# A change to a kernel

A Trainium2 kernel in raw Bass. Each change is traced through the code before it is run; then its result is given, and at the end why.

## The inputs

From the reference program:

~~~python
kernel_name = 'mk_decoder_postln_d1_seqx_r4_2d93b8'
~~~

The reference program's inputs, by name, type and shape:

~~~text
x: float32 [4, 1024, 256]
ctx_1024: float32 [4, 64, 256]
mask_1x1xSxS2_bk1: bool [1, 1, 1024, 64]
L0_attn_Wq: float32 [256, 256]
L0_attn_bq: float32 [256]
L0_attn_Wk: float32 [256, 256]
L0_attn_bk: float32 [256]
L0_attn_Wv: float32 [256, 256]
L0_attn_bv: float32 [256]
L0_attn_Wo: float32 [256, 256]
L0_attn_bo: float32 [256]
L0_xattn_w_q: float32 [256, 256]
L0_xattn_w_k: float32 [256, 256]
L0_xattn_w_v: float32 [256, 256]
L0_xattn_w_o: float32 [256, 256]
L0_ffn_w_gate: float32 [1024, 256]
L0_ffn_w_up: float32 [1024, 256]
L0_ffn_w_down: float32 [256, 1024]
~~~

## The kernel

This version passes the check below. Parts that the changes do not touch are left out, as marked.

~~~python
from contextlib import ExitStack
import concourse.bass as bass
from concourse import mybir
F32 = mybir.dt.float32
BF16 = mybir.dt.bfloat16
U8 = mybir.dt.uint8
ALU = mybir.AluOpType
ACT = mybir.ActivationFunctionType
AX = mybir.AxisListType
P = 128
BANK = 512
NBANK = 8
EPS = 1e-5
QMIN = 1e-5
QMAX = 127.0
ROUND = 1.5 * 2.0 ** 23
NEG = -1e30
OFF = -2.0 ** 100
# ... lines 19 to 29 stand in the diff
BIAS_AT = 16
class Signal:
    def __init__(self, sem, setup, per):
        self.sem, self.setup, self.per = sem, setup, per
    def at(self, b, n):
        return n if b is None else b * self.per + (self.setup + n)
# ... lines 36 to 42 stand in the diff
        self.beside = [u for u in units if u.beside]
        self.units, self.made = [u for u in units if not u.beside], 0
        self.find = {(u.kind, u.idx): u for u in units}
        for u in self.beside + self.units:
# ... lines 47 to 58 stand in the diff
            self.count[u.taker] += 1
            u.taken = self.count[u.taker]
def decoder_layer(nc, x, ctx, mask, Wq, bq, Wk, bk, Wv, bv, Wo, bo, Xq, Xk, Xv, Xo, Wgate, Wup, Wdown, out):
    NB, T, C = x.shape
# ... lines 63 to 65 left out
    F = Wgate.shape[0]
    TB, CC, FC = T // P, C // P, F // P
    HG = 4
    NG = H // HG
    HC = P // D
    QC = T // BANK
    TH = BANK // P
# ... lines 73 to 75 left out
    SCALE = float(D) ** -0.5
    WCOUNT = 1.0 / (F * C)
    SLOTS = 4
    assert P % D == 0 and T % BANK == 0 and 2 * TK == P and SH % 32 == 0 and C == 2 * P
    pieces = [(t, e, h) for e in range(CC) for t in range(2) for h in range(QC)]
    NP = len(pieces)
    assert NP == CC * SLOTS
    def projected(beside):
        return ([Unit("xT", (c, h), "dve", beside=beside) for h in range(QC) for c in range(CC)]
                + [Unit("kq", n, "dve", beside=beside) for n in range(NP)])
    def ctx_units():
        return [Unit("ctxT", 0, "act")] + [Unit("k2", e, "dve") for e in range(CC)] + [Unit("v2", 0, "dve")]
    def prologue_units():
        units = projected(False) + [Unit("v", t, "dve") for t in range(TB)]
        units += [Unit("xwT", n, "act") for n in range(4)] + ctx_units() + [Unit("maskT", 0, "act")]
        units += [Unit("wsum", 0, "dve")] + [Unit("wT", (n, d), "act") for n in range(2) for d in range(CC)]
        return units + [Unit("wdT", o, "act") for o in range(CC)]
    LAG_T, LAG_D = 2, 3
    def batch_units(following):
        units = projected(True) if following else []
        for h in range(QC):
            units += [Unit("yT", (c, h), "act") for c in range(CC)]
            units += [Unit("o", t, "dve") for t in range(h * TH, (h + 1) * TH)]
        v_units = [Unit("v", t, "dve") for t in range(TB)] if following else []
        def queries(h):
            return [Unit("x1T", (c, h), "act") for c in range(CC)] + [Unit("q2", (e, h), "act") for e in range(CC)]
        def maxima(h):
            return [Unit("max2", (t, e), "dve") for t in range(h * TH, (h + 1) * TH) for e in range(CC)]
        units += v_units[:TH] + queries(0) + v_units[TH:TH + 2] + maxima(0) + v_units[TH + 2:] + queries(1)
        units += [Unit("max2T", 0, "dve")]
        for p, m in zip(range(H // 2), maxima(1)):
            units += [Unit("score2", (p, 0), "act"), m]
        units += [Unit("max2T", 1, "dve")]
        pv2 = [(g, h) for h in range(QC) for g in range(NG)]
        for n, (g, h) in enumerate(pv2):
            units += [Unit("pv2", (g, h), "act")]
            units += [Unit("turn2", pv2[n - 1], "dve")] if n else []
            if (g, h) == (0, 1):
                units += [Unit("y2T", (c, 0), "act") for c in range(CC)] + [Unit("o2", t, "dve") for t in range(TH)]
            scores = {(0, 0): (0,), (1, 0): (1,), (2, 0): (2,), (3, 0): (3,), (0, 1): (4, 5), (1, 1): (6, 7)}
            units += [Unit("score2", (p, 1), "act") for p in scores.get((g, h), ())]
        units += [Unit("turn2", pv2[-1], "dve")]
        units += [Unit("y2T", (c, 1), "act") for c in range(CC)] + [Unit("o2", t, "dve") for t in range(TH, TB)]
        units += [Unit("xqT", (c, 0), "act") for c in range(CC)]
        for t in range(TB + LAG_D):
            if t == TH:
                units += [Unit("xqT", (c, 1), "act") for c in range(CC)]
# ... lines 123 to 133 stand in the diff
    steps = []
    for g in range(NG):
        for c in range(QC):
            kbs = (c + 1) * BANK // P
            for kb in range(kbs):
                off = max(0, kb * P - c * BANK)
                steps.append((g, c, kb, off, kb * P >= c * BANK, kb == 0, kb == kbs - 1))
    NS = len(steps)
    SPG = NS // NG
    ends = [n for n, s in enumerate(steps) if s[6]]
    diag_count = [sum(s[4] for s in steps[:n + 1]) for n in range(NS)]
    max_units = []
    for qb in range(TB):
        w = (qb + 1) * P
        if w <= BANK:
            n = 1 if BANK // w == 3 else BANK // w
            max_units += [(qb, 0, w, list(range(h, min(h + n, HG))), True) for h in range(0, HG, n)]
        else:
            for h in range(HG):
                max_units += [(qb, 0, BANK, [h], False), (qb, BANK, w - BANK, [h], True)]
# ... lines 154 to 183 stand in the diff
    bank_turns(final)
    x_v = x.rearrange("b (t p) c -> b p t c", p=P)
    out_v = out.rearrange("b (t p) c -> b p t c", p=P)
    scratch = nc.dram_tensor("parts_dram", [2, 3, C, T], BF16).ap()
    with ExitStack() as st:
# ... lines 189 to 192 left out
        gateT, upT = sb("gateT", [P, CC, F], BF16), sb("upT", [P, CC, F], BF16)
# ... lines 194 to 196 left out
        ident, ident_h = sb("ident", [P, P]), sb("ident_h", [P, P], BF16)
# ... lines 198 to 204 left out
        round_c, unround_c = sb("round_c", [P, 1]), sb("unround_c", [P, 1])
# ... lines 206 to 217 left out
        probs = sb("probs", [P, 3, HG, BANK])
        o_sb = sb("o_sb", [P, 2, BANK])
# ... lines 220 to 229 left out
        amax2, qs2, dq_d = sb("amax2", [P, TB]), sb("qs2", [P, TB]), sb("dq_d", [P, TB])
        some_parts = sb("some_parts", [P, 2, 3, BANK], BF16)
        region = sb("region", [P, 2 * CC * T])
        CT = CC * T
        probs_f = probs[:].rearrange("p s h q -> p (s h q)")
        def view(at, n, dt=F32):
            v = probs_f[:, at:at + n]
            return v.bitcast(dt) if dt != F32 else v
        x_next = region[:, 0:CT].rearrange("p (t c) -> p t c", t=TB)
        full = region[:, CT:CT + 2 * BANK].rearrange("p (n q) -> p n q", n=2)
        rests = region[:, CT + 2 * BANK:CT + 4 * BANK].rearrange("p (n q) -> p n q", n=2)
        part_n = 3 * BANK // 2
        parts = [some_parts[:, n, :, :] for n in range(2)]
        parts += [region[:, n * part_n:(n + 1) * part_n].bitcast(BF16).rearrange("p (i q) -> p i q", i=3) for n in range(2)]
        turned = region[:, CT:2 * CT].rearrange("p (c t) -> p c t", c=CC)
        q2T = region[:, 0:CT].rearrange("p (c t) -> p c t", c=CC)
        q2h = view(4 * F, CT // 2, BF16).rearrange("p (c t) -> p c t", c=CC)
# ... lines 247 to 256 stand in the diff
        tern = [view(n * F, CT // 2, BF16) for n in (2, 3, 0)]
        mask_h = shift2T[:, 0:TB * TK]
        mask_raw = shift2T[:, TB * TK:TB * TK * 3 // 2].bitcast(U8)
        ps = st.enter_context(nc.psum_tensor("ps", [P, NBANK, BANK], F32))
        def bank_h(k):
            return ps[:, k, :].bitcast(BF16)
        def sem(name, setup=0, per=0):
            return Signal(st.enter_context(nc.semaphore(name)), setup, per)
# ... lines 265 to 282 left out
        unit_ready = sem("unit_ready", prologue.made, whole.made)
        act_taken = sem("act_taken", prologue.count["act"], whole.count["act"])
        dve_taken = sem("dve_taken", prologue.count["dve"], whole.count["dve"])
# ... lines 286 to 290 left out
        stack_loaded = [sem(f"stack_loaded{e}", 0, 16 * 2 * len(Q_PART)) for e in range(CC)]
        max_scores = sem("max_scores", 0, NM * NG)
        max_taken = sem("max_taken", 0, NM * NG)
# ... lines 294 to 296 left out
        scores_ready = sem("scores_ready", 0, 2 * NS)
        probs_ready = sem("probs_ready", 0, 2 * NS)
        probs_masked = sem("probs_masked", 0, diag_count[-1])
        mask_begun = st.enter_context(nc.semaphore("mask_begun"))
        pv_done = sem("pv_done", 0, NS)
        o_copied = sem("o_copied", 0, NG * QC)
        o_turned = sem("o_turned", 0, NG * QC)
        rden_ready = sem("rden_ready", 0, 2 * NG * QC)
        y_ready = sem("y_ready", 0, NG * QC)
        aggregate_begun = st.enter_context(nc.semaphore("aggregate_begun"))
        stats_made = sem("stats_made", 0, 3 * QC)
        stats_ready = sem("stats_ready", 0, 3 * QC)
        veps_ready = sem("veps_ready", 0, 3 * QC)
        rstd_ready = sem("rstd_ready", 0, 3 * QC)
        normed = sem("normed", 0, 3 * TB)
        dve_small = sem("dve_small", 0, 2 * QC + 2 * TB)
        x_scaled = sem("x_scaled", 0, QC)
# ... lines 314 to 323 stand in the diff
        def _(sp):
            def store_parts(bt, e):
                for n, (t, e_n, h) in enumerate(pieces):
                    if e_n == e:
                        sp.wait_ge(low_ready.sem, low_ready.at(bt, n + 1))
                        sp.dma_start(scratch[t, :, e * P:(e + 1) * P, h * BANK:(h + 1) * BANK].rearrange("i p q -> p i q"),
                                     parts[n % SLOTS]).then_inc(part_stored[n % SLOTS].sem, 16)
            def load_stacks(b, bt, e):
                for m in range(SLOTS):
# ... lines 333 to 339 stand in the diff
                                     ).then_inc(stack_loaded[e].sem, 16)
            def load_shift(bt, g):
                sp.wait_ge(shift_turned.sem, shift_turned.at(bt, g + 1))
                row = q_stack[SH:SH + 1, g * HG:(g + 1) * HG, :].rearrange("o h (t i q) -> o i (h t) q", i=HG, q=P // HG)
                for i in range(HG):
                    sp.dma_start(row[:, i], shiftT[i * 32:(i + 1) * 32, :]).then_inc(shift_loaded.sem, 16)
            sp.dma_start(y[:], x_v[0]).then_inc(first_loaded.sem, 16)
            for dst, src in ((wk, Wk), (wq, Wq)):
                sp.dma_start(dst[:], src.rearrange("(c p) n -> p c n", p=P)).then_inc(kq_loaded.sem, 16)
            for dst, src in ((bq_c, bq), (bk_c, bk)):
                sp.dma_start(dst[:], src.rearrange("(c p) -> p c", p=P),
                             allow_slow_non_contiguous=True).then_inc(kq_loaded.sem, 16)
            sp.dma_start(wv[:], Wv.rearrange("(c p) n -> p c n", p=P)).then_inc(v_loaded.sem, 16)
            sp.dma_start(bv_b[:], bv.partition_broadcast(P)).then_inc(v_loaded.sem, 16)
            for dst, src in zip(xraw, (Xq, Xk, Xv, Xo)):
                sp.dma_start(dst.rearrange("p (c n) -> p c n", c=CC),
                             src.rearrange("(c p) n -> p c n", p=P)).then_inc(xw_loaded.sem, 16)
            for r in range(2):
                sp.dma_start(ctx_t[r * TK:(r + 1) * TK, :], ctx[0]).then_inc(ctx_loaded.sem, 16)
            sp.dma_start(mask_raw.rearrange("p (t k) -> p t k", k=TK),
                         mask[0, 0].rearrange("(t p) k -> p t k", p=P)).then_inc(xw_loaded.sem, 16)
            sp.dma_start(bo_b[:], bo.partition_broadcast(P)).then_inc(wo_loaded.sem, 16)
            sp.dma_start(wo[:], Wo.rearrange("(c p) n -> p c n", p=P)).then_inc(wo_loaded.sem, 16)
            for dst, src in zip(raw, (Wgate, Wup, Wdown)):
                sp.dma_start(dst.rearrange("p (c n) -> p c n", n=src.shape[1]),
# ... lines 365 to 370 left out
            sp.wait_ge(tern_ready.sem, 3)
            sp.sem_inc(stored.sem, stored.setup)
            def batch(b, plan, following):
                if following:
                    sp.dma_start(x_next, x_v[b + 1]).then_inc(x_loaded.sem, 16)
                sp.wait_ge(stored.sem, stored.at(b, 0))
                sp.dma_start(xt[:], x_v[b]).then_inc(res_loaded.sem, 16)
                for g in range(EARLY, NG):
                    load_shift(b, g)
                if following:
# ... lines 381 to 384 left out
                    sp.wait_ge(unit_ready.sem, unit_ready.at(b, plan.find["yT", (0, 0)].ready))
                    for r in range(2):
                        sp.dma_start(ctx_t[r * TK:(r + 1) * TK, :], ctx[b + 1]).then_inc(ctx_loaded.sem, 16)
# ... lines 388 to 390 left out
                sp.wait_ge(normed.sem, normed.at(b, 3 * TB))
                sp.dma_start(out_v[b], xt[:]).then_inc(stored.sem, 16)
# ... lines 393 to 395 left out
            sp.wait_ge(stored.sem, (NB + 1) * stored.per)
# ... lines 397 to 453 left out
        def _(pe):
            def turn(u, src):
                c, h = u.idx
                for i in range(TH):
                    mm = pe.transpose(ps[:, u.bank, i * P:(i + 1) * P], src[:, h * TH + i, c * P:(c + 1) * P], ident[:])
                return mm
# ... lines 460 to 469 left out
            def make(b, bt, plan, u):
                kind, k, find = u.kind, u.bank, plan.find
# ... lines 472 to 481 left out
                elif kind == "kq":
# ... lines 483 to 485 left out
                    pe.wait_ge(dve_taken.sem, dve_taken.at(b, find["xT", (CC - 1, h)].taken))
# ... lines 487 to 491 left out
                elif kind == "ctxT":
                    pe.wait_ge(ctx_loaded.sem, ctx_loaded.at(bt, 32))
                    for d in range(CC):
                        mm = pe.transpose(ps[:, k, d * P:(d + 1) * P], ctx_t[:, d * P:(d + 1) * P], ident[:])
                elif kind == "k2":
                    pe.wait_ge(act_taken.sem, act_taken.at(b, find["ctxT", 0].taken))
# ... lines 498 to 531 left out
                elif kind == "yT":
                    pe.wait_ge(y_ready.sem, y_ready.at(b, NG * QC))
                    mm = turn(u, y)
                elif kind == "o":
                    pe.wait_ge(act_taken.sem, act_taken.at(b, find["yT", (CC - 1, u.idx // TH)].taken))
# ... lines 537 to 540 left out
                elif kind == "q2":
                    pe.wait_ge(act_taken.sem, act_taken.at(b, find["x1T", (CC - 1, u.idx[1])].taken))
                    mm = project(k, xw[0], turned, *u.idx)
                elif kind == "max2":
                    t, e = u.idx
                    pe.wait_ge(act_taken.sem, act_taken.at(b, find["q2", (e, t // TH)].taken))
# ... lines 547 to 550 left out
                elif kind == "max2T":
                    h = u.idx
                    pe.wait_ge(dve_taken.sem, dve_taken.at(b, find["max2", ((h + 1) * TH - 1, CC - 1)].taken))
                    for i in range(TH):
                        mm = pe.transpose(bank_h(k)[0:H, i * P:(i + 1) * P], shift2[:, h * TH + i, :], ident_h[:])
                elif kind == "score2":
                    p, h = u.idx
                    pe.wait_ge(dve_taken.sem, dve_taken.at(b, find["max2T", h].taken))
                    e, i = 2 * p // HC, 2 * p % HC
                    q = slice(h * BANK, (h + 1) * BANK)
# ... lines 561 to 566 left out
                elif kind == "pv2":
                    g, h = u.idx
                    pe.wait_ge(act_taken.sem, act_taken.at(b, find["score2", (2 * g + 1, h)].taken))
# ... lines 570 to 573 left out
                elif kind == "turn2":
                    n = pv2_order.index(u.idx)
                    pe.wait_ge(act_taken.sem, act_taken.at(b, find["pv2", u.idx].taken))
                    for i in range(TH):
                        mm = pe.transpose(ps[:, k, i * P:(i + 1) * P], o_sb[:, n % 2, i * P:(i + 1) * P], ident[:])
                elif kind == "y2T":
                    pe.wait_ge(dve_taken.sem, dve_taken.at(b, find["turn2", (NG - 1, u.idx[1])].taken))
                    mm = turn(u, y)
                elif kind == "o2":
                    pe.wait_ge(act_taken.sem, act_taken.at(b, find["y2T", (CC - 1, u.idx // TH)].taken))
# ... lines 584 to 592 stand in the diff
                    for f in range(F // BANK):
                        for d in range(CC):
# ... lines 595 to 604 stand in the diff
                                       start=(f == 0), stop=(f == FC - 1))
# ... lines 606 to 624 stand in the diff
                        pe.wait_ge(max_taken.sem, n - SETUP_MAX_BANKS + 1)
                    bank = NBANK - SETUP_MAX_BANKS + n % SETUP_MAX_BANKS
                for j, hl in enumerate(heads):
                    h = g * HG + hl
                    mm = pe.matmul(ps[:, bank, j * w:(j + 1) * w], q_stack[0:KR, h, qb * P:(qb + 1) * P],
                                   k_stack[0:KR, h, k0:k0 + w], start=True, stop=not diag)
                    if diag:
                        mm = pe.matmul(ps[:, bank, (j + 1) * w - P:(j + 1) * w], ident_h[:], causal[:],
                                       start=False, stop=True)
                mm.then_inc(max_scores.sem, 1)
            def scores(b, n, pair):
                g, c, kb, off, diag, first, last = steps[n]
# ... lines 637 to 639 left out
                for i in range(2):
                    h = g * HG + 2 * pair + i
                    mm = pe.matmul(ps[:, 2 * pair + i, 0:BANK - off], k_stack[0:SH + 1, h, kb * P:(kb + 1) * P],
                                   q_stack[0:SH + 1, h, c * BANK + off:(c + 1) * BANK], start=True, stop=True)
                mm.then_inc(scores_ready.sem, 1)
            def outputs(b, n):
                g, c, kb, off, diag, first, last = steps[n]
# ... lines 647 to 649 left out
                if first and g > 0:
                    pe.wait_ge(y_ready.sem, y_ready.at(b, (g - 1) * QC + c + 1))
                for i in range(HG):
                    mm = pe.matmul(ps[DV * i:DV * (i + 1), 4 + c, off:BANK], v_aug[:, kb, g * HG + i, :],
                                   probs[:, n % 3, i, 0:BANK - off], start=first, stop=last)
                mm.then_inc(pv_done.sem, 1)
            def attention(b, plan):
                pe.wait_ge(act_taken.sem, act_taken.at(b, 0))
                pe.wait_ge(dve_taken.sem, dve_taken.at(b, 0))
                for n in range(NS + 3):
# ... lines 660 to 666 stand in the diff
                            g = n // SPG
                            pe.wait_ge(shift_loaded.sem, shift_loaded.at(b, 16 * HG * (g + 1)))
                        some(1)
                        scores(b, n, 0)
                        some(1)
                        scores(b, n, 1)
                        some(1)
# ... lines 674 to 679 stand in the diff
                        pe.wait_ge(o_copied.sem, o_copied.at(b, m + 1))
                        for i in range(TH):
                            mm = pe.transpose(ps[:, 4 + c, i * P:(i + 1) * P], o_sb[:, m % 2, i * P:(i + 1) * P], ident[:])
                        mm.then_inc(o_turned.sem, 1)
                    if plan.beside and n < NS:
                        for u in pre_work[n]:
                            side_free(b, plan, u)
                            make(b, b + 1, plan, u)
            pe.wait_ge(pool_ready.sem, 2)
            for u in prologue.units:
                if u.kind == "xwT" and u.idx == 0:
                    pe.wait_ge(consts_ready.sem, 1)
                make(None, 0, prologue, u)
# ... lines 693 to 706 stand in the diff
        @block.scalar
        def _(act):
            def take(b, bt, plan, u):
                act.wait_ge(unit_ready.sem, unit_ready.at(b, u.ready))
                kind, k, find = u.kind, u.bank, plan.find
                if kind in ("yT", "x1T", "y2T"):
                    c, h = u.idx
                    ins = act.activation(turned[:, c, h * BANK:(h + 1) * BANK], ps[:, k, :], ACT.Copy)
                elif kind == "ctxT":
                    ins = act.activation(ctxT[:].rearrange("p d k -> p (d k)"), ps[:, k, 0:CC * P], ACT.Copy)
                elif kind == "xwT":
                    ins = act.activation(xw[u.idx][:].rearrange("p d e -> p (d e)"), ps[:, k, :], ACT.Copy)
                elif kind == "maskT":
                    ins = act.activation(maskT[:], bank_h(k)[0:TK, :], ACT.Copy)
                elif kind == "wT":
                    n, d = u.idx
                    ins = act.activation((gateT, upT)[n][:, d, :], bank_h(k), ACT.Copy)
                elif kind == "wdT":
                    ins = act.activation(downT[:, :, u.idx * P:(u.idx + 1) * P],
                                         bank_h(k).rearrange("p (f o) -> p f o", f=FC), ACT.Copy)
                elif kind == "q2":
                    e, h = u.idx
                    if bt is not None and u.idx == (0, 0):
                        for sig in part_stored:
                            act.wait_ge(sig.sem, sig.at(bt, sig.per))
                    for dst in (q2h, q2T):
                        ins = act.activation(dst[:, e, h * BANK:(h + 1) * BANK], ps[:, k, :], ACT.Copy, scale=SCALE)
                elif kind == "score2":
                    p, h = u.idx
                    if h > 0:
                        act.wait_ge(unit_ready.sem, unit_ready.at(b, find["pv2", (p // 2, h - 1)].ready))
                    ins = act.activation(p2[:, p, :], ps[:, k, :], ACT.Exp)
                elif kind == "pv2":
                    n = pv2_order.index(u.idx)
                    if n >= 2:
                        act.wait_ge(unit_ready.sem, unit_ready.at(b, find["turn2", pv2_order[n - 2]].ready))
# ... lines 743 to 749 stand in the diff
                    if u.idx % TH == 0:
                        act.wait_ge(dq_ready.sem, dq_ready.at(b, u.idx // TH + 1))
                    ins = act.activation(gated[:, u.idx % 2, :], ps[:, k:k + 2, :].rearrange("p n f -> p (n f)"),
                                         ACT.Silu, scale=dq_g[:, u.idx:u.idx + 1])
# ... lines 754 to 794 stand in the diff
                        g, c, kb, off, diag, first, last = steps[n]
                        for pair in range(2):
                            act.wait_ge(scores_ready.sem, scores_ready.at(b, 2 * n + pair + 1))
                            if n >= 3 and pair == 0:
                                act.wait_ge(pv_done.sem, pv_done.at(b, n - 2))
                            act.activation(probs[:, n % 3, 2 * pair:2 * pair + 2, 0:BANK - off],
                                           ps[:, 2 * pair:2 * pair + 2, 0:BANK - off], ACT.Exp
                                           ).then_inc(probs_ready.sem, 1)
                    if n - 2 in ends:
# ... lines 804 to 807 left out
                        act.activation(o_sb[:, m % 2, :], ps[:, 4 + steps[n - 2][1], :], ACT.Copy
                                       ).then_inc(o_copied.sem, 1)
            units(None, 0, prologue)
            with act.Fori(0, NB - 1) as b:
                attention(b)
                units(b, b + 1, whole)
# ... lines 814 to 816 left out
        def _(dve):
            def high(b, bt, plan, n):
                if n >= SLOTS:
                    dve.wait_ge(part_stored[n % SLOTS].sem, part_stored[n % SLOTS].at(bt, 16 * (n // SLOTS)))
                dve.wait_ge(dve_taken.sem, dve_taken.at(b, plan.find["kq", n].taken))
                dve.tensor_copy(parts[n % SLOTS][:, 0, :], full[:, n % 2, :]).then_inc(high_ready.sem, 1)
            def rest(bt, n):
                if n >= 2:
                    dve.wait_ge(low_ready.sem, low_ready.at(bt, n - 1))
                dve.wait_ge(high_ready.sem, high_ready.at(bt, n + 1))
                dve.tensor_tensor(rests[:, n % 2, :], full[:, n % 2, :], parts[n % SLOTS][:, 0, :], ALU.subtract
                                  ).then_inc(rest_ready.sem, 1)
            def middle_low(bt, n):
                dve.wait_ge(rest_ready.sem, rest_ready.at(bt, n + 1))
                dve.tensor_copy(parts[n % SLOTS][:, 1, :], rests[:, n % 2, :]).then_inc(mid_ready.sem, 1)
                dve.wait_ge(mid_ready.sem, mid_ready.at(bt, n + 1))
# ... lines 833 to 846 left out
            def normalise(b, m, src, g, c, ready):
# ... lines 848 to 850 left out
                dve.tensor_tensor(
# ... lines 852 to 854 left out
                    ALU.mult).then_inc(ready.sem, 1)
            def take(b, bt, plan, u):
                dve.wait_ge(unit_ready.sem, unit_ready.at(b, u.ready))
                kind, k, find = u.kind, u.bank, plan.find
# ... lines 859 to 861 left out
                elif kind == "kq":
                    n = u.idx
                    t, e, h = pieces[n]
                    if b is None and n == 0:
                        dve.wait_ge(bias_scaled.sem, 1)
                    if n >= 2:
                        dve.wait_ge(rest_ready.sem, rest_ready.at(bt, n - 1))
                    bias, scale = ((bk_c, 1.0), (bqs_c, SCALE))[t]
                    ins = dve.tensor_scalar(full[:, n % 2, :], ps[:, k, :], scale, bias[:, e:e + 1], ALU.mult, ALU.add)
                elif kind == "v":
                    ins = dve.tensor_tensor(v_aug[:, u.idx, :, 0:D], ps[:, k, 0:C].rearrange("p (h d) -> p h d", d=D),
                                            bv_b[:].rearrange("p (h d) -> p h d", d=D), ALU.add)
                elif kind == "k2":
                    for dst in (k2h, k2):
                        ins = dve.tensor_tensor(dst[:, u.idx, :, :], ps[:, k, 0:TK].unsqueeze(1).broadcast_to([P, HC, TK]),
# ... lines 877 to 883 left out
                elif kind in ("o", "o2"):
                    if kind == "o" and u.idx == 0:
                        dve.wait_ge(biased.sem, biased.at(b, TB))
                    ins = dve.tensor_tensor(xt[:, u.idx, :], ps[:, k, 0:C], xt[:, u.idx, :], ALU.add)
                elif kind == "max2":
                    t, e = u.idx
                    ins = dve.tensor_reduce(shift2[:, t, e * HC:(e + 1) * HC],
                                            ps[:, k, :].rearrange("p (h k) -> p h k", k=TK), AX.X, ALU.max, negate=True)
                elif kind == "max2T":
                    ins = dve.tensor_copy(shift2T[0:H, u.idx * BANK:(u.idx + 1) * BANK], bank_h(k)[0:H, 0:BANK])
                elif kind == "turn2":
                    g, h = u.idx
                    normalise(b, NG * QC + pv2_order.index(u.idx), ps[:, k, :], g, h, dve_taken)
                    return
# ... lines 898 to 906 stand in the diff
                    dve.wait_ge(dq_d_ready.sem, dq_d_ready.at(b, t + 1))
                    ins = dve.scalar_tensor_tensor(xt[:, t, :], ps[:, k, 0:C], dq_d[:, t:t + 1], xt[:, t, :],
                                                   ALU.mult, ALU.add)
                ins.then_inc(dve_taken.sem, 1)
            def norm_stats(b, i, h, summed):
# ... lines 912 to 915 left out
                dve.wait_ge(stats_made.sem, stats_made.at(b, i * QC + h + 1))
# ... lines 917 to 920 left out
                dve.wait_ge(stats_ready.sem, stats_ready.at(b, i * QC + h + 1))
                dve.tensor_scalar(veps[:, h * TH:(h + 1) * TH], mv[:, h * TH:(h + 1) * TH, 1], EPS, None, ALU.add
                                  ).then_inc(veps_ready.sem, 1)
            def norm_apply(b, i, h):
                dve.wait_ge(rstd_ready.sem, rstd_ready.at(b, i * QC + h + 1))
# ... lines 926 to 929 left out
            def link(b, ins):
                small[0] += 1
                ins.then_inc(dve_small.sem, 1)
                dve.wait_ge(dve_small.sem, dve_small.at(b, small[0]))
            def quantise(b, h):
                half_t = slice(h * TH, (h + 1) * TH)
                dve.wait_ge(normed.sem, normed.at(b, TB + (h + 1) * TH))
                link(b, dve.tensor_reduce(amax[:, half_t], xt[:, half_t, :], AX.X, ALU.max, apply_absolute_value=True))
                link(b, dve.reciprocal(qs[:, half_t], amax[:, half_t]))
                dve.tensor_scalar(qs[:, half_t], qs[:, half_t], 1.0 / QMIN, QMAX, ALU.min, ALU.mult
                                  ).then_inc(x_scaled.sem, 1)
                dve.tensor_scalar(dq_g[:, half_t], amax[:, half_t], QMIN, wdq[:, 0:1], ALU.max, ALU.mult)
                dve.tensor_scalar(dq_u[:, half_t], amax[:, half_t], QMIN, wdq[:, 1:2], ALU.max, ALU.mult
# ... lines 943 to 949 stand in the diff
                dve.tensor_scalar(dq_d[:, t:t + 1], amax2[:, t:t + 1], QMIN, wdq[:, 2:3], ALU.max, ALU.mult
                                  ).then_inc(dq_d_ready.sem, 1)
            def take_max(b, plan, g, i):
                qb, k0, w, heads, diag = max_units[i]
                n = g * NM + i
                if plan is not prologue:
                    bank = plan.side_bank[g, i]
                else:
                    bank = NBANK - SETUP_MAX_BANKS + n % SETUP_MAX_BANKS
                dve.wait_ge(max_scores.sem, max_scores.at(b, n + 1))
                dve.tensor_reduce(shift[:, g % 2, k0 // BANK, heads[0]:heads[-1] + 1, qb],
                                  ps[:, bank, 0:len(heads) * w].rearrange("p (h w) -> p h w", w=w),
                                  AX.X, ALU.max, negate=True).then_inc(max_taken.sem, 1)
                if i == NM - 1:
                    dve.wait_ge(max_taken.sem, max_taken.at(b, n + 1))
                    dve.tensor_tensor(shift_h[:].rearrange("p (h t) -> p h t", t=TB), shift[:, g % 2, 0, :, :],
                                      shift[:, g % 2, 1, :, :], ALU.min).then_inc(shift_ready.sem, 1)
                    dve.wait_ge(shift_ready.sem, shift_ready.at(b, g + 1))
                    if g > 0:
                        dve.wait_ge(shift_loaded.sem, shift_loaded.at(b, 16 * HG * g))
                    dve.transpose(shiftT[:], shift_h[:]).then_inc(shift_turned.sem, 1)
            def attention(b, plan):
# ... lines 972 to 977 stand in the diff
                        dve.wait_ge(o_turned.sem, o_turned.at(b, m + 1))
                        normalise(b, m, ps[:, 4 + c, :], g, c, y_ready)
                    if plan.beside and n < NS:
                        for u in pre_work[n]:
                            prepare(b, b + 1, plan, u)
            def units(b, bt, plan):
                small[0] = 0
                for u in plan.units:
                    at = (u.kind, u.idx)
                    if u.kind == "v" and b is None and u.idx == 0:
# ... lines 988 to 991 left out
                    if u.kind == "wsum":
                        dve.wait_ge(ffn_loaded.sem, 48)
                        for n in range(3):
                            ins = dve.tensor_reduce(wsum[:, n:n + 1], raw[n], AX.X, ALU.add, apply_absolute_value=True)
                        ins.then_inc(wsum_ready.sem, 1)
                    if u.kind in ("xT", "kq"):
                        prepare(b, bt, plan, u)
                    elif u.taker == "dve":
                        take(b, bt, plan, u)
# ... lines 1001 to 1010 left out
                    if at == ("o2", TH - 1):
                        norm_stats(b, 1, 0, u)
                    if at == ("score2", (7, 1)):
# ... lines 1014 to 1063 left out
def kernel(**inputs):
# ... lines 1065 to 1069 left out
    for name in _INS:
        a = np.ascontiguousarray(inputs[name])
        arrays[f"in_{name}"] = a
        args.append(nc.dram_tensor(f"in_{name}", a.shape, mybir.dt.from_np(a.dtype), kind="ExternalInput").ap())
    shape = inputs["x"].shape
    args.append(nc.dram_tensor("out_x", shape, F32, kind="ExternalOutput").ap())
# ... lines 1076 to 1078 left out
~~~

## The check

Each version is built for the chip and then run in the instruction-level simulator with its race detector on. The run must end, and the outputs must be finite and agree with the reference within bounds. A version can fail by a data race, a semaphore race, a deadlock, NaN or inf, wrong values, a read of memory that it has not written, or a refusal by the build. The simulator fills memory that was never written with NaN and refuses most reads of bytes that still belong to an earlier tile.

## Change 1, to the kernel above

~~~diff
--- before.py
+++ after.py
@@ -19,11 +19,14 @@
 Q_PART = [0, 0, 1, 1, 0, 2]
 K_PART = [0, 1, 0, 1, 2, 0]
 MAX_BANK = 6
-EARLY_MAXIMA = 64
+EARLY_MAXIMA = 76
+PACE_TAIL = [2, 2, 2]
 PACE = {"o": 1, "v": 1, "pv2": 1, "turn2": 1, "o2": 1, "score2": 2}
 PACE_AT = {("o", 3): 0, ("o", 4): 0, ("o", 7): 0, ("v", 0): 0, ("o2", 3): 0, ("score2", (4, 1)): 0, ("score2", (5, 1)): 1,
-           ("score2", (7, 1)): 0, ("pv2", (1, 1)): 0, ("turn2", (0, 1)): 0, ("o2", 7): 0, ("down", 5): 3, ("down", 7): 3,
-           **{("score2", (p, 0)): 3 for p in range(8)}}
+           ("score2", (7, 1)): 0, ("pv2", (1, 1)): 0, ("turn2", (0, 1)): 0, ("o2", 7): 0, ("down", 7): 2,
+           ("yT", (1, 0)): 2, ("yT", (1, 1)): 2, ("x1T", (1, 0)): 2, ("x1T", (1, 1)): 2, ("y2T", (1, 0)): 2,
+           ("y2T", (1, 1)): 2, **{("score2", (p, 0)): 3 for p in range(8)}}
+PACE_FROM = 2
 PACE_STEP = {0: 4, 128: 3, 256: 3, 384: 2}
 PRE_AT = [16, 18, 20, 22, 25, 27, 29, 31, 34, 37, 40, 43]
 SETUP_MAX_BANKS = 4
@@ -36,7 +39,7 @@
 class Unit:
     def __init__(self, kind, idx, taker, nbank=1, beside=False):
         self.kind, self.idx, self.taker, self.nbank, self.beside = kind, idx, taker, nbank, beside
-        self.maxima = []
+        self.maxima, self.bank = [], None
 class Plan:
     def __init__(self, units):
         pos, owner, self.count = 0, [None] * NBANK, {"act": 0, "dve": 0}
@@ -47,12 +50,12 @@
             self.made += 1
             u.ready = self.made
             u.free = {"act": 0, "dve": 0}
-            if not u.beside:
+            if u.kind != "down" and not u.beside:
                 if pos % MAX_BANK + u.nbank > MAX_BANK or pos % u.nbank:
                     pos += 1
                 u.bank = pos % MAX_BANK
                 pos += u.nbank
-            for k in range(u.bank, u.bank + u.nbank) if not u.beside else []:
+            for k in range(u.bank, u.bank + u.nbank) if u.bank is not None else []:
                 if owner[k] is not None:
                     u.free[owner[k].taker] = max(u.free[owner[k].taker], owner[k].taken)
                 owner[k] = u
@@ -123,11 +126,11 @@
             if t < TB:
                 units += [Unit("gate", t, "act", 2), Unit("up", t, "dve", 2)]
             if LAG_T <= t < TB + LAG_T:
-                units += [Unit("hT", t - LAG_T, "act")]
+                units += [Unit("hT", t - LAG_T, "act", 2)]
+            if following and t == TB:
+                units += ctx_units()
             if t >= LAG_D:
                 units += [Unit("down", t - LAG_D, "dve")]
-            if following and t == TB + 1:
-                units += ctx_units()
         return units
     prologue, whole, final = Plan(prologue_units()), Plan(batch_units(True)), Plan(batch_units(False))
     pv2_order = [u.idx for u in whole.units if u.kind == "pv2"]
@@ -154,30 +157,37 @@
     NM = len(max_units)
     stream = [(g, i) for g in range(NG) for i in range(NM)]
     first_maxima, late = stream[:EARLY_MAXIMA], stream[EARLY_MAXIMA:]
-    early = first_maxima
+    early = first_maxima[sum(PACE_TAIL):]
     for u in whole.units:
         n = PACE_AT.get((u.kind, u.idx), PACE.get(u.kind, 0))
         u.maxima, early = early[:n], early[n:]
     max_work = []
     for g, c, kb, off, diag, first, last in steps:
-        max_work.append(late[:PACE_STEP[off]])
-        late = late[PACE_STEP[off]:]
+        n = PACE_STEP[off] if len(max_work) >= PACE_FROM else 0
+        max_work.append(late[:n])
+        late = late[n:]
     EARLY = EARLY_MAXIMA // NM
     assert not early and not late
     for g in range(EARLY, NG):
         assert (g, NM - 1) in sum(max_work[:g * SPG], [])
+    tail_maxima = [first_maxima[sum(PACE_TAIL[:n]):sum(PACE_TAIL[:n + 1])] for n in range(3)]
     assert PRE_AT[len(whole.beside) // 2 - 1] > SPG * NG // CC
     pre_work = [[whole.beside[m] for m, at in enumerate(PRE_AT) if at == n] for n in range(NS)]
     def bank_turns(plan):
-        turn = [("max", m) for m in first_maxima]
+        turn = []
         for n in range(NS):
             turn += [("max", m) for m in max_work[n]]
             turn += [("pre", u) for u in pre_work[n] if plan.beside]
+        if plan.beside:
+            turn += [("early", m) for m in first_maxima[:sum(PACE_TAIL)]]
+        for u in plan.units:
+            turn += [("down", u)] if u.kind == "down" else []
+            turn += [("early", m) for m in u.maxima]
         bank, before = {}, {}
         for n, (kind, what) in enumerate(turn):
             bank[what] = MAX_BANK + n % (NBANK - MAX_BANK)
             before[what] = turn[n - (NBANK - MAX_BANK)] if n >= NBANK - MAX_BANK else None
-            if kind == "pre":
+            if kind in ("pre", "down"):
                 what.bank = bank[what]
         plan.side_bank, plan.side_before = bank, before
     bank_turns(whole)
@@ -247,10 +257,8 @@
         p2 = probs[:, 0:2, :, :].rearrange("p s h q -> p (s h) q")
         xqr = q_stack[:, H // 2:H, :].rearrange("p h t -> p (h t)")[:, 0:2 * CT].bitcast(F32).rearrange("p (t c) -> p t c", t=TB)
         gated = region[:, 0:2 * F].rearrange("p (n f) -> p n f", n=2)
-        hid = region[:, CT:CT + 2 * F].rearrange("p (n f) -> p n f", n=2)
-        hq = view(2 * F, F, BF16).rearrange("p (n f) -> p n f", n=2)
+        hid = [region[:, CT + n * F:CT + (n + 1) * F] for n in range(2)] + [view(2 * F, F)]
         hT = view(3 * F, F, BF16).rearrange("p (n f t) -> p n f t", n=2, f=FC)
-        xq = view(4 * F, CT // 2, BF16).rearrange("p (t c) -> p t c", t=TB)
         xqT = view(5 * F, CT // 2, BF16).rearrange("p (c t) -> p c t", c=CC)
         raw = [xt[:].rearrange("p t c -> p (t c)"), view(0, CT), view(4 * F, CT)]
         xraw = [view(2 * F + n * CC * C, CC * C) for n in range(4)]
@@ -314,10 +322,8 @@
         x_rounded = sem("x_rounded", 0, QC)
         dq_ready = sem("dq_ready", 0, QC)
         dq_d_ready = sem("dq_d_ready", 0, TB)
-        xq_ready = sem("xq_ready", 0, QC)
         hid_scaled = sem("hid_scaled", 0, TB)
         hid_rounded = sem("hid_rounded", 0, TB)
-        hq_ready = sem("hq_ready", 0, TB)
         stored = sem("stored", 16, 16)
         block = st.enter_context(nc.Block())
         @block.sync
@@ -333,7 +339,7 @@
                     sp.wait_ge(part_stored[m].sem, part_stored[m].at(bt, 16 * (e + 1)))
                 for t, (stack, order) in enumerate(((k_stack, K_PART), (q_stack, Q_PART))):
                     if b is not None and t == 1 and e == CC - 1:
-                        sp.wait_ge(xq_ready.sem, xq_ready.at(b, QC))
+                        sp.wait_ge(unit_ready.sem, unit_ready.at(b, whole.find["xqT", (CC - 1, QC - 1)].ready))
                     for j, i in enumerate(order):
                         sp.dma_start(stack[j * D:(j + 1) * D, e * HC:(e + 1) * HC, :],
                                      scratch[t, i, e * P:(e + 1) * P, :].rearrange("(h d) n -> d h n", d=D)
@@ -584,9 +590,8 @@
                     mm = project_tokens(u, xw[3], turned)
                 elif kind == "xqT":
                     c, h = u.idx
-                    pe.wait_ge(xq_ready.sem, xq_ready.at(b, h + 1))
-                    for i in range(TH):
-                        mm = pe.transpose(bank_h(k)[:, i * P:(i + 1) * P], xq[:, h * TH + i, c * P:(c + 1) * P], ident_h[:])
+                    pe.wait_ge(x_rounded.sem, x_rounded.at(b, h + 1))
+                    mm = turn(u, xqr)
                 elif kind in ("gate", "up"):
                     pe.wait_ge(act_taken.sem, act_taken.at(b, find["xqT", (CC - 1, u.idx // TH)].taken))
                     w = gateT if kind == "gate" else upT
@@ -595,10 +600,12 @@
                             mm = pe.matmul(ps[:, k + f, :], xqT[:, d, u.idx * P:(u.idx + 1) * P],
                                            w[:, d, f * BANK:(f + 1) * BANK], start=(d == 0), stop=(d == CC - 1))
                 elif kind == "hT":
-                    pe.wait_ge(hq_ready.sem, hq_ready.at(b, u.idx + 1))
+                    pe.wait_ge(hid_rounded.sem, hid_rounded.at(b, u.idx + 1))
                     for f in range(FC):
-                        mm = pe.transpose(bank_h(k)[:, f * P:(f + 1) * P], hq[:, u.idx % 2, f * P:(f + 1) * P], ident_h[:])
+                        mm = pe.transpose(ps[:, k:k + 2, :].rearrange("p n f -> p (n f)")[:, f * P:(f + 1) * P],
+                                          hid[u.idx % len(hid)][:, f * P:(f + 1) * P], ident[:])
                 elif kind == "down":
+                    side_free(b, plan, u)
                     pe.wait_ge(act_taken.sem, act_taken.at(b, find["hT", u.idx].taken))
                     for f in range(FC):
                         mm = pe.matmul(ps[:, k, 0:C], hT[:, u.idx % 2, f, :], downT[:, f, :],
@@ -606,19 +613,22 @@
                 mm.then_inc(unit_ready.sem, 1)
             def side_free(b, plan, what):
                 kind, before = plan.side_before[what] or (None, None)
-                if kind == "max":
+                if kind in ("max", "early"):
                     g, i = before
-                    pe.wait_ge(max_taken.sem, max_taken.at(b, g * NM + i + 1))
-                if kind == "pre":
+                    bm = b + 1 if kind == "early" else b
+                    pe.wait_ge(max_taken.sem, max_taken.at(bm, g * NM + i + 1))
+                if kind in ("pre", "down"):
                     pe.wait_ge(dve_taken.sem, dve_taken.at(b, before.taken))
-            def max_unit(b, plan, g, i):
+            def max_unit(b, bt, plan, g, i):
                 qb, k0, w, heads, diag = max_units[i]
                 n = g * NM + i
                 if i == 0 and g % (NG // CC) == 0:
                     e = g * CC // NG
-                    pe.wait_ge(stack_loaded[e].sem, stack_loaded[e].at(b, stack_loaded[e].per))
+                    pe.wait_ge(stack_loaded[e].sem, stack_loaded[e].at(bt, stack_loaded[e].per))
                 if plan is not prologue:
                     side_free(b, plan, (g, i))
+                    if (g, i) == stream[EARLY_MAXIMA]:
+                        pe.wait_ge(max_taken.sem, max_taken.at(bt, EARLY_MAXIMA))
                     bank = plan.side_bank[g, i]
                 else:
                     if n >= SETUP_MAX_BANKS:
@@ -660,7 +670,7 @@
                     work = list(max_work[n]) if n < NS else []
                     def some(count):
                         for g, i in work[:count]:
-                            max_unit(b, plan, g, i)
+                            max_unit(b, b, plan, g, i)
                         del work[:count]
                     if n < NS:
                         if n % SPG == 0:
@@ -674,6 +684,9 @@
                     if 1 <= n <= NS:
                         outputs(b, n - 1)
                     some(NM)
+                    if n >= NS and plan.beside:
+                        for g, i in tail_maxima[n - NS]:
+                            max_unit(b, b + 1, plan, g, i)
                     if n - 3 in ends:
                         m = ends.index(n - 3)
                         c = steps[n - 3][1]
@@ -693,14 +706,15 @@
             pe.wait_ge(act_taken.sem, prologue.count["act"])
             pe.wait_ge(dve_taken.sem, prologue.count["dve"])
             for g, i in first_maxima:
-                max_unit(0, prologue, g, i)
+                max_unit(None, 0, prologue, g, i)
+            pe.wait_ge(max_taken.sem, EARLY_MAXIMA)
             pe.wait_ge(wo_loaded.sem, 32)
             with pe.Fori(0, NB - 1) as b:
                 attention(b, whole)
                 for u in whole.units:
                     make(b, b + 1, whole, u)
                     for g, i in u.maxima:
-                        max_unit(b + 1, whole, g, i)
+                        max_unit(b, b + 1, whole, g, i)
             attention(NB - 1, final)
             for u in final.units:
                 make(NB - 1, None, final, u)
@@ -743,7 +757,7 @@
                     ins = act.activation(o_sb[:, n % 2, :], ps[:, k, :], ACT.Copy)
                 elif kind == "xqT":
                     c, h = u.idx
-                    ins = act.activation(xqT[:, c, h * BANK:(h + 1) * BANK], bank_h(k)[:, 0:BANK], ACT.Copy)
+                    ins = act.activation(xqT[:, c, h * BANK:(h + 1) * BANK], ps[:, k, :], ACT.Identity, bias=unround_c[:, 0:1])
                 elif kind == "gate":
                     if u.idx >= 2:
                         act.wait_ge(dve_taken.sem, dve_taken.at(b, find["up", u.idx - 2].taken))
@@ -754,41 +768,30 @@
                 elif kind == "hT":
                     if u.idx >= 2:
                         act.wait_ge(unit_ready.sem, unit_ready.at(b, find["down", u.idx - 2].ready))
-                    ins = act.activation(hT[:, u.idx % 2, :, :].rearrange("p f t -> p (f t)"), bank_h(k), ACT.Copy)
+                    ins = act.activation(hT[:, u.idx % 2, :, :].rearrange("p f t -> p (f t)"),
+                                         ps[:, k:k + 2, :].rearrange("p n f -> p (n f)"), ACT.Identity, bias=unround_c[:, 0:1])
                 ins.then_inc(act_taken.sem, 1)
             def round_hidden(b, t):
                 act.wait_ge(hid_scaled.sem, hid_scaled.at(b, t + 1))
-                act.activation(hid[:, t % 2, :], hid[:, t % 2, :], ACT.Identity, bias=round_c[:, 0:1],
+                act.activation(hid[t % len(hid)], hid[t % len(hid)], ACT.Identity, bias=round_c[:, 0:1],
                                scale=qs2[:, t:t + 1]).then_inc(hid_rounded.sem, 1)
-            def hidden_whole(b, plan, t):
-                act.wait_ge(hid_rounded.sem, hid_rounded.at(b, t + 1))
-                if t >= 2:
-                    act.wait_ge(unit_ready.sem, unit_ready.at(b, plan.find["hT", t - 2].ready))
-                act.activation(hq[:, t % 2, :], hid[:, t % 2, :], ACT.Identity, bias=unround_c[:, 0:1]
-                               ).then_inc(hq_ready.sem, 1)
-            def whole_tokens(b, h):
+            def round_tokens(b, h):
                 act.wait_ge(x_scaled.sem, x_scaled.at(b, h + 1))
                 for t in range(h * TH, (h + 1) * TH):
                     ins = act.activation(xqr[:, t, :], xt[:, t, :], ACT.Identity, bias=round_c[:, 0:1], scale=qs[:, t:t + 1])
                 ins.then_inc(x_rounded.sem, 1)
-                act.wait_ge(x_rounded.sem, x_rounded.at(b, h + 1))
-                act.activation(xq[:, h * TH:(h + 1) * TH, :].rearrange("p t c -> p (t c)"),
-                               xqr[:, h * TH:(h + 1) * TH, :].rearrange("p t c -> p (t c)"), ACT.Identity,
-                               bias=unround_c[:, 0:1]).then_inc(xq_ready.sem, 1)
             def units(b, bt, plan):
                 for u in plan.units:
                     if (u.kind, u.idx) == ("xqT", (0, 0)):
-                        whole_tokens(b, 0)
+                        round_tokens(b, 0)
                     if (u.kind, u.idx) == ("gate", 1):
-                        whole_tokens(b, 1)
+                        round_tokens(b, 1)
                     if u.taker == "act":
                         take(b, bt, plan, u)
                     if u.kind == "up" and u.idx >= 1:
                         round_hidden(b, u.idx - 1)
-                        hidden_whole(b, plan, u.idx - 1)
                     if u.kind == "hT" and u.idx == TB - LAG_T:
                         round_hidden(b, TB - 1)
-                        hidden_whole(b, plan, TB - 1)
             def attention(b):
                 for n in range(NS + 2):
                     if n < NS:
@@ -898,9 +901,9 @@
                 elif kind == "up":
                     t = u.idx
                     dve.wait_ge(act_taken.sem, act_taken.at(b, find["gate", t].taken))
-                    if t >= 2:
-                        dve.wait_ge(hq_ready.sem, hq_ready.at(b, t - 1))
-                    ins = dve.scalar_tensor_tensor(hid[:, t % 2, :], ps[:, k:k + 2, :].rearrange("p n f -> p (n f)"),
+                    if t >= len(hid):
+                        dve.wait_ge(unit_ready.sem, unit_ready.at(b, find["hT", t - len(hid)].ready))
+                    ins = dve.scalar_tensor_tensor(hid[t % len(hid)], ps[:, k:k + 2, :].rearrange("p n f -> p (n f)"),
                                                    dq_u[:, t:t + 1], gated[:, t % 2, :], ALU.mult, ALU.mult)
                 elif kind == "down":
                     t = u.idx
@@ -943,7 +946,7 @@
                                   ).then_inc(dq_ready.sem, 1)
             def hidden_quantum(b, plan, t):
                 dve.wait_ge(dve_taken.sem, dve_taken.at(b, plan.find["up", t].taken))
-                link(b, dve.tensor_reduce(amax2[:, t:t + 1], hid[:, t % 2, :], AX.X, ALU.max, apply_absolute_value=True))
+                link(b, dve.tensor_reduce(amax2[:, t:t + 1], hid[t % len(hid)], AX.X, ALU.max, apply_absolute_value=True))
                 link(b, dve.reciprocal(qs2[:, t:t + 1], amax2[:, t:t + 1]))
                 dve.tensor_scalar(qs2[:, t:t + 1], qs2[:, t:t + 1], 1.0 / QMIN, QMAX, ALU.min, ALU.mult
                                   ).then_inc(hid_scaled.sem, 1)
@@ -972,6 +975,9 @@
                 for n in range(NS + 3):
                     for g, i in max_work[n] if n < NS else []:
                         take_max(b, plan, g, i)
+                    if n >= NS and plan.beside:
+                        for g, i in tail_maxima[n - NS]:
+                            take_max(b + 1, plan, g, i)
                     if n - 3 in ends:
                         m = ends.index(n - 3)
                         g, c = steps[n - 3][0:2]
~~~

### Trace

1. The diff in order.
   - Constants: `EARLY_MAXIMA` 64→76, plus `PACE_TAIL`, `PACE_AT` and `PACE_FROM`.
   - `Unit.bank` starts as None. `Plan` gives `down` no bank among 0–5.
   - `hT` takes two banks. The ctx units move before `down` 5.
   - `bank_turns` gives banks 6/7 to late maxima, pre units, early maxima and downs.
   - `hid` becomes three buffers, the third at `view(2 * F, F)`. `hq` and `xq` go, with `xq_ready` and `hq_ready`.
   - SP's upper q_stack load waits on `xqT` (1,1) ready.
   - PE transposes fp32 `xqr` and `hid`. ACT unrounds while evacuating.
   - `side_free` gains early/down kinds, `max_unit` gains `bt`, and the attention tail issues six maxima of batch b+1. DVE mirrors these.

2. Sizes. A bf16 bank holds 1024 values and `wT` fills it with a row of `gateT`, so F=1024 and FC=8. C=256, CC=2. PSUM q tiling and `score2` p in 0..7 give H=16, D=16, HC=8. The pace keys ("o",7) and `yT` (1,1) fit T=1024, TB=8, QC=2, so CT=2048.

3. Do the maxima counts close? The units of one group are 1+2+4+4+32, so NM=43, and NM·NG=172. Six go to the tail, leaving 70 for units. Paces offer: o 5, v 7, pv2 7, turn2 7, o2 6, score2 24+11, yT/x1T/y2T 12, down 2, in all 81. Slices past the end are empty, so `early` is exhausted. Late is 96; each group offers 24+6+6+4=40, and the first two steps drop 7. Offered: 33 by step 12, 73 by 24, 113 by 36; needed 10, 53, 96. All asserts hold. EARLY=76//43=1, as before.

4. Do PE and DVE agree on banks 6/7? In attention PE drains `work` by `some(NM)` before tail and pre work, matching the turn list. In units, `make(down)` precedes `u.maxima`, again as listed. For an early predecessor `bm = b + 1` and `max_taken.at(bm, g*NM+i+1)`. DVE increments 96 late for b, then 76 for b+1, so the count at (b+1, n) is 172(b+1)+n. For a down or pre predecessor `dve_taken.at(b, before.taken)` holds. Matches.

5. The first two turns have `before` None. The first late maximum waits `max_taken.at(bt, 76)`, which covers every early maximum, and PE's queue places the second behind it. The last downs are covered by `dve_taken.at(b, 0)` at attention start. The prologue uses banks 4–7 and PE then waits `max_taken` 76. The final plan has no pre or early: late maxima, then downs, with the same waits.

6. Tail maxima at n=48, 49, 50. Banks 6/7 are apart from output banks 4/5. They read heads 0–3 of the new batch after `stack_loaded[0].at(b+1, per)`. Old readers of the lower half end at step 24, and the printed assert has PRE_AT[5]=27 > 24. Could that wait hang? The e=0 stack needs pieces 0–3, pre units 4–7 at steps 25–31. SP must issue it before its `yT` wait: four lines before that wait are left out, three after it, so the place is not shown. The wait `e == CC - 1` only delays the last q load. The assert ties e=0 to attention steps, which fits an in-attention load, but does not show it.

7. DVE at n=48 takes two, 49 two, and 50 two before its `o_turned` wait. PE issues the two at 50 before the transposes. ends holds 47, so the last normalise is at 50. No cycle. `shift[:, 0]` of group 2 was consumed by the `ALU.min`, waited through `shift_ready`, before the tail.

8. `xqr` lifetime. ACT writes it in upper heads of q_stack and PE reads it after `x_rounded.at(b, h+1)`. The old SP guard was on ACT's read; the new one is the ready of `xqT` (1,1), the last transpose. The Trainium skill's tensor engine page has matmuls complete in program order, so all four transposes are done. Early maxima read heads 0–7 only. Closed by that wait.

9. `hid[2]` at columns 2048–3071 of probs overlaps p2 slot 1. up 2 waits `unit_ready`, after every pv2 read. hT occupies 3072–4095 and xqT 5120–6143, so they are disjoint. Next attention's ACT writes to slot 1 come behind scores, which PE issues after all takings. `hid[0:2]` cover region 2048–4095, clear of gated at 0–2047.

10. Reuse: up 3 writes hid[0] after the ready of hT 0; up 7 writes hid[1] after hT 4. hT t-3 is issued in iteration t-1, so no cycle. The hT ready implies ACT's in-place rounding and DVE's maximum were over. The removed `hq_ready` wait protected only the same bytes. hT 7 buffer reuse still waits down 5.

11. Values. Rounded values are 1.5·2^23+q, exact in fp32. The skill's PSUM page says transposes write the input dtype uncast. ACT computes one fused add of `unround_c`, giving an integer within 127, exact in bf16. The fp32 identity matches fp32 input. Eight 128-column transposes fill two aligned banks without crossing one.

12. Plan allocation. hT with nbank 2 is aligned by `pos % u.nbank`; its free counts cover both owners. `down` has free zeros and gets `side_free`. It writes bank 6/7, disjoint from all ring units.

13. Ctx move. Order is now hT 6, ctxT, k2 ×2, v2, down 5. All cross-attention readers precede. ACT runs `round_hidden(7)` after hT 6 and before ctxT; it needs DVE's `hidden_quantum(7)`. If DVE's hook stood at down 5, k2 would block. The hook lines are left out; a place at up 7 or hT 6 is safe.

14. New maxima after x1T (1,h) and y2T: PE needs DVE's norm before x1T, and DVE's hooks for it are partly unseen. y2T needs only turn2, taken earlier. A bad order is not shown.

15. No printed line fails. The riskiest new access is the tail maxima reading next-batch stacks, closed against stale data by `stack_loaded[e].at(bt, ...)`; a hang through unseen SP or DVE hook order is the remaining risk. Forecast: the version should pass.

Verdict before the run: it passes the check (chance of passing: 80 in 100).

### Result

The version passed the check.

## Why change 1 passed

A near version failed with a data race:

~~~text
PsumBankConflict: PSUM bank conflict (core 0): PE WRITE(ps) and the earlier DVE READ(ps) both use PSUM bank 4, partitions 0-31, and nothing orders them: the earlier instruction is DVE instruction #151 and engine PE is only synchronized with DVE instructions through #150.
Prior Instruction I-7140 : DVE TensorReduce wait:S[max_scores]>=73 out=[dt.float32@shift_set+78:[[128, 128], [8, 1]]] in=[dt.float32@ps_set+2048:[[4096, 128], [512, 1], [1, 512]]] op=AluOpType.max axis=AxisListType.X negate=True  update:S[max_taken]++1
[cut]
~~~

From that version to this one:

~~~diff
--- before.py
+++ after.py
@@ -708,4 +708,5 @@
             for g, i in first_maxima:
                 max_unit(None, 0, prologue, g, i)
+            pe.wait_ge(max_taken.sem, EARLY_MAXIMA)
             pe.wait_ge(wo_loaded.sem, 32)
             with pe.Fori(0, NB - 1) as b:
~~~

The place most easily broken is the hand-over from prologue maxima to the first attention. In the prologue `bank = NBANK - SETUP_MAX_BANKS + n % SETUP_MAX_BANKS` puts maxima in banks 4–7. The last four, n = 72 to 75, use banks 4, 5, 6 and 7. PE's only wait between them is `max_taken.sem, n - SETUP_MAX_BANKS + 1`, which for n = 75 asks for 72, so the reads of all four are uncovered. `outputs` writes `4 + c`, starting with bank 4. `PACE_FROM = 2` removes maxima from steps 0 and 1, so no later maximum wait comes first.

The near version shows this. The DVE reduce waits for `max_scores` 73, so it is n = 72 in bank 4, and PE is synchronized only through the instruction before it. The message does not name the PE instruction; it is likely the first `outputs` matmul. `pe.wait_ge(max_taken.sem, EARLY_MAXIMA)` asks for all 76 and closes banks 4–7.

Before the change, 64 maxima ended in the prologue, bank 4 was last used by n = 60, and step 0 issued n = 64. Its `side_free` waited for `max_taken` 63 before any output. The rule is in the Trainium skill's PSUM page and the message: two engines on one bank and quadrant must be ordered.

On a chip. No chip run of this version is shown, and a pass in the simulator leaves that open.

The trace in hindsight. The forecast was right. Step 5 decided it: "The prologue uses banks 4–7 and PE then waits `max_taken` 76", though it did not work out that the exposed access is the first output matmul in bank 4. Step 6 is false where it says "Old readers of the lower half end at step 24": groups 0 and 1 are steps 0 to 23, so the last is 23. The bank and pace counts recount correctly. Steps 6, 13 and 14 rested on left-out SP and DVE hook lines; the pass settles that none of them deadlocks or races in the simulator.

To carry over. When a change moves or drops the work whose slot-reuse waits ended a PSUM phase, list the last use of each bank in that phase and find the wait that precedes the next writer of that bank, since a ring wait of depth four leaves the last four reads uncovered.
